# A change to a kernel

A Trainium2 kernel in raw Bass. Each change is traced through the code before it is run; then its result is given, and at the end why.

## The inputs

The reference program's inputs, by name, type and shape:

~~~text
L0_attn_x: float32 [8, 512, 128]
L0_attn_wq_w: float32 [128, 128]
L0_attn_wq_b: float32 [128]
L0_attn_wk_w: float32 [128, 128]
L0_attn_wk_b: float32 [128]
L0_attn_wv_w: float32 [128, 128]
L0_attn_wv_b: float32 [128]
L0_ffn_w1_w: float32 [512, 128]
L0_ffn_w1_s: float32 [512]
L0_ffn_w2_w: float32 [512, 128]
L0_ffn_w2_s: float32 [512]
L0_ffn_h1_w: float32 [512, 512]
L0_ffn_h1_s: float32 [512]
L0_ffn_h2_w: float32 [512, 512]
L0_ffn_h2_s: float32 [512]
L0_ffn_w3_w: float32 [128, 512]
L0_ffn_w3_s: float32 [128]
L1_attn_Wq: float32 [128, 128]
L1_attn_Wk: float32 [128, 128]
L1_attn_Wv: float32 [128, 128]
L1_attn_Wo: float32 [128, 128]
L1_ffn_w_gate: float32 [352, 128]
L1_ffn_w_up: float32 [352, 128]
L1_ffn_w_down: float32 [128, 352]
L2_attn_norm_w: float32 [128]
L2_attn_Wq: float32 [128, 128]
L2_attn_bq: float32 [128]
L2_attn_Wk: float32 [128, 128]
L2_attn_bk: float32 [128]
L2_attn_Wv: float32 [128, 128]
L2_attn_bv: float32 [128]
L2_attn_Wo: float32 [128, 128]
L2_attn_bo: float32 [128]
L2_ffn_wqkv: float32 [2, 128, 1536]
L2_ffn_q_scale: float32 [2, 64]
L2_ffn_k_scale: float32 [2, 64]
L2_ffn_wo: float32 [2, 512, 128]
L2_ffn_ln_g: float32 [2, 128]
L2_ffn_ln_b: float32 [2, 128]
L2_ffn_w1: float32 [2, 128, 682]
L2_ffn_b1: float32 [2, 682]
L2_ffn_w2: float32 [2, 341, 128]
L2_ffn_b2: float32 [2, 128]
L3_attn_Wk: float32 [32, 128]
L3_attn_Wv: float32 [32, 128]
L3_attn_Wq: float32 [32, 128]
L3_attn_Wo: float32 [128, 32]
L3_attn_ckw: float32 [32, 4]
L3_attn_ckb: float32 [32]
L3_attn_cvw: float32 [32, 4]
L3_attn_cvb: float32 [32]
L3_attn_cqw: float32 [32, 4]
L3_attn_cqb: float32 [32]
L3_attn_mW1: float32 [32, 32]
L3_attn_mW2: float32 [32, 32]
L3_attn_aW: float32 [32, 128]
L3_attn_ab: float32 [32]
L3_attn_eW: float32 [32, 128]
L3_attn_eb: float32 [32]
L3_attn_tW: float32 [32, 128]
L3_attn_tb: float32 [32]
L3_attn_norm_g: float32 [128]
L3_attn_gW: float32 [128, 128]
L3_attn_gb: float32 [128]
L3_ffn_w12: float32 [8, 512, 128]
L3_ffn_w3: float32 [8, 128, 256]
L3_ffn_gate_w: float32 [8, 128]
~~~

## The kernel

This version passes the check below. Parts that the changes do not touch are left out, as marked.

~~~python
from contextlib import ExitStack
import numpy as np
import concourse.bass as bass
from concourse import mybir
F32 = mybir.dt.float32
BF16 = mybir.dt.bfloat16
U32 = mybir.dt.uint32
U16 = mybir.dt.uint16
ALU = mybir.AluOpType
ACT = mybir.ActivationFunctionType
AX = mybir.AxisListType
P = 128
BATCH, T, D = 8, 512, 128
NT = T // P
H, HD = 16, 8
NG = H // 4
# ... lines 17 to 22 left out
E3, H3 = 8, 256
BELOW = 1.0 - 2.0 ** -22
# ... lines 25 to 31 stand in the diff
    def tick(self, ins):
        self.n += 1
        ins.then_inc(self.sem, 1)
    def wait(self):
        if self.n:
            self.eng.wait_ge(self.sem, self.n)
    def do(self, ins):
        self.tick(ins)
        self.wait()
class Kit:
    def __init__(self, nc, ctx):
        self.nc = nc
        self.pool = [ctx.enter_context(nc.semaphore(f"sig{i}")) for i in range(POOL)]
        self.saved = ctx.enter_context(nc.semaphore("parts_saved"))
        self.spread = [ctx.enter_context(nc.semaphore(f"quad_spread{g}")) for g in range(NG)]
        self.factor_stored = ctx.enter_context(nc.semaphore("factor_stored"))
        self.late_landed = ctx.enter_context(nc.semaphore("late_landed"))
        first = self.pool[0].num
        assert [s.num for s in self.pool + [self.saved] + self.spread + [self.factor_stored]] == list(
            range(first, first + POOL + NG + 2))
# ... lines 52 to 56 left out
def sbuf(nc, ctx, name, shape, dt=F32):
    NAMED[name] = NAMED.get(name, 0) + 1
    if NAMED[name] > 1:
        name = f"{name}_{NAMED[name]}"
    return ctx.enter_context(nc.sbuf_tensor(name, shape, dt))
def keep_busy(nc, K, bank, n):
    for _ in range(n):
        nc.tensor.matmul(K.ps[:, bank, :], K.identb[:, :], K.filler[:, :], start=True, stop=True)
# ... lines 65 to 71 left out
    ch.do(nc.vector.tensor_reduce(s, blocks(V), AX.X, ALU.max, apply_absolute_value=True))
# ... lines 73 to 110 left out
def prepare(nc, K, layer, beside=None, then=None, save=None):
# ... lines 112 to 114 left out
    beside = beside or Beside().start(nc)
# ... lines 116 to 121 left out
    with ExitStack() as tmp:
# ... lines 123 to 125 left out
        with nc.Block() as block:
# ... lines 127 to 232 left out
            def _(act):
# ... lines 234 to 241 left out
                for m, b in enumerate((bq, bk)):
                    act.wait_ge(projected, m + 1)
                    nc.scalar.activation(parts[:, m, 0, :], K.ps[:, 4 + m, :], ACT.Identity,
                                         bias=0.0 if b is None else b).then_inc(first, 1)
# ... lines 246 to 254 left out
def spread_loads(nc, K, engine, queries=True, keys=True):
# ... lines 256 to 268 left out
class Beside:
    BEFORE = 0
# ... lines 271 to 276 stand in the diff
    scalar = vector = gpsimd = tensor
    def run(self, work, step=1 << 20):
        while self.due.setdefault(id(work), -(1 << 10)) <= step:
            self.due[id(work)] = next(work, 1 << 30)
    def start(self, nc):
        self.due, self.started = {}, True
        self.on_tensor, self.on_scalar = self.tensor(nc.tensor), self.scalar(nc.scalar)
        self.on_vector, self.on_gpsimd = self.vector(nc.vector), self.gpsimd(nc.gpsimd)
        return self
def attention(nc, K, causal, wo=None, bo=None, combine=True, beside=None, after_store=False,
              waits_first=0, fetched=False, x_in=None, load=None, probs=None):
    (scored, reduced, turned, hi_ready, lo_ready, masked, rows, scored2, exped, weighed, oT_ready, oturned, vec,
     att_ready, att_turned, attT_ready, projected) = K.pool[0:17]
# ... lines 290 to 298 left out
    beside = beside or Beside()
    beside.first_read, beside.first_uses = reduced, PER * NG
    if not beside.started:
        beside.start(nc)
    scale = float(1.0 / np.sqrt(HD))
# ... lines 304 to 308 left out
        second = [2 * a, 2 * a + 1] if 0 <= a < 8 * NG else []
# ... lines 310 to 314 left out
        _, maxima, second, _, _ = at_step(s)
        uses += [("maxima", g) for g in maxima] + [("second", m) for m in second]
    place = {use: i for i, use in enumerate(uses)}
    def bank(*use):
        return 2 + place[use] % 3
    with ExitStack() as tmp:
# ... lines 321 to 325 left out
        with nc.Block() as block:
            @block.tensor
            def _(pe):
# ... lines 329 to 360 left out
                for s in range(STEPS):
# ... lines 362 to 369 left out
                    for g in back:
# ... lines 371 to 375 left out
                        if waits_first and second:
                            bank_read("second", second[0])
                            keep_busy(nc, K, bank("second", second[0]), 3)
                    for n, m in zip((first + [None, None])[0:2], (second + [None, None])[0:2]):
                        if n is not None:
                            first_scores(n)
                            if causal and beside.FILLERS_FROM <= s < LAG:
                                keep_busy(nc, K, 3, 2 if waits_first and n == first[0] and s else 1)
                        if m is not None:
                            second_scores(m)
                            if causal and s > 8 * NG + 1 and beside.KEEPS_BUSY:
                                keep_busy(nc, K, 0, 1)
# ... lines 388 to 394 stand in the diff
                            pe.wait_ge(exped, 4 * (q + 1))
                        if g and k == 0:
                            pe.wait_ge(att_ready, g)
                        q0 = k * P if causal else 0
                        for j in range(4):
                            mm = nc.tensor.matmul(K.ps[32 * j:32 * j + 32, 5, q0:T], K.v32[:, k, 4 * g + j, :],
# ... lines 401 to 406 stand in the diff
                beside.run(beside.on_tensor)
                if wo is not None:
                    pe.wait_ge(att_ready, NG)
# ... lines 410 to 416 left out
                    mm.then_inc(projected, 1)
                keep_busy(nc, K, 3, 8 if causal else 12)
            @block.scalar
            def _(act):
                for s in range(-beside.BEFORE, STEPS):
                    _, maxima, second, weigh, _ = at_step(s)
# ... lines 423 to 528 left out
        K.clear(spread=True)
# ... lines 530 to 533 left out
    def __init__(self, nc, K, ctx):
        self.nc, self.K = nc, K
        self.hid, self.gelu_done, self.out_done, self.g_in, self.g_ready, self.tanh_done = K.pool[24:30]
        self.h = K.region
        self.g = sbuf(nc, ctx, "hid_b", [P, 4, T])
        self.gate, self.half = K.g[:, :, :], self.g[:, 0, :].rearrange("p (t d) -> p t d", t=NT)
    def tensor(self, pe):
        nc, K = self.nc, self.K
# ... lines 542 to 561 left out
    def scalar(self, act):
        nc, K = self.nc, self.K
        for layer, (s, dst) in enumerate(((K.s0_h1, self.g), (K.s0_h2, self.h))):
            for c in range(4):
                n = 4 * layer + c
                yield (4 * n + 3) * self.LAST_STEP // 32
                act.wait_ge(self.hid, n + 1)
                nc.scalar.activation(dst[:, c, :], K.ps[:, 6 + n % 2, :], ACT.Gelu,
                                     scale=s[:, c:c + 1]).then_inc(self.gelu_done, 1)
        yield self.OUT_STEP + NT + 1
        act.wait_ge(self.g_in, 1)
        nc.scalar.activation(self.half, K.g[:, :, :], ACT.Tanh, scale=0.5).then_inc(self.tanh_done, 1)
    def vector(self, dve):
        nc, K = self.nc, self.K
# ... lines 576 to 584 left out
class Fp4Ffn(Beside):
# ... lines 586 to 591 left out
    def __init__(self, nc, K, ctx, early):
        self.nc, self.K = nc, K
        (self.vec, self.xq_ready, self.turned, self.xqT_ready, self.projected, self.silu_done, self.h_done,
         self.hq_ready, self.hturned, self.hT_ready, self.down, self.g_ready) = K.pool[24:36]
        self.tanh_done = K.pool[36]
        self.xq = early[:, 0, :].rearrange("p (t d) -> p t d", t=NT)
        flat = K.region[:, :, :].rearrange("p c t -> p (c t)")
        self.xqT = flat[:, 3 * T:4 * T]
        self.h = flat[:, 0:NT * I1].rearrange("p (t i) -> p t i", t=NT)
        self.hT = sbuf(nc, ctx, "h1T", [P, 3, T])
        self.scr = fp4_scratch(nc, ctx, NT * I1, self.hT[:, :, :].rearrange("p c t -> p (c t)"))
        self.half, self.gate = [self.hT[:, i, :].rearrange("p (t d) -> p t d", t=NT) for i in range(2)]
    def tensor(self, pe):
        nc, K = self.nc, self.K
# ... lines 606 to 610 left out
        for t in range(NT):
# ... lines 612 to 614 left out
            else:
                pe.wait_ge(self.h_done, t)
            nc.tensor.matmul(K.ps[:, 6, 0:I1], self.xqT[:, t * P:(t + 1) * P], K.w_gu[:, 0:I1],
                             start=True, stop=True)
            nc.tensor.matmul(K.ps[:, 7, 0:I1], self.xqT[:, t * P:(t + 1) * P], K.w_gu[:, I1:2 * I1],
                             start=True, stop=True).then_inc(self.projected, 1)
        for c in range(3):
# ... lines 622 to 628 stand in the diff
            for t in range(NT):
                mm = nc.tensor.transpose(K.ps[0:n, 6 + c % 2, t * P:(t + 1) * P], self.h[:, t, c * P:c * P + n],
                                         K.ident[:, :])
            mm.then_inc(self.hturned, 1)
        for t in range(NT):
            yield self.DOWN_STEP + t
            if t == 0:
                pe.wait_ge(self.hT_ready, 3)
# ... lines 637 to 642 left out
        nc, K = self.nc, self.K
# ... lines 644 to 659 left out
    def vector(self, dve):
        nc, K = self.nc, self.K
        ch = Chain(dve, self.vec)
# ... lines 663 to 681 left out
        nc.vector.engine_nop().then_inc(self.hq_ready, 1)
        yield self.DOWN_STEP + NT + 1
        dve.wait_ge(self.tanh_done, 1)
        nc.vector.scalar_tensor_tensor(self.gate, self.half, 1.0, K.ps[:, 7, :].rearrange("p (t d) -> p t d", t=NT),
                                       ALU.add, ALU.mult).then_inc(self.g_ready, 1)
class LateExperts(Beside):
    def __init__(self, nc, K, early):
        self.nc, self.K = nc, K
        (self.vec, self.up, self.silu_done, self.hid_ready, self.out_done, self.used, self.gate_projected,
# ... lines 691 to 697 stand in the diff
    ADD = -2.9, -1.2, 1
    GATE, GATE_READ, SCORES, DONE = -20, -8.5, -1, 8
    def tensor(self, pe):
        nc, K = self.nc, self.K
        def down(i):
            pe.wait_ge(self.hid_ready, 2 * i + 2)
            if i:
                pe.wait_ge(self.used, i)
            for t in range(NT):
                for c in range(2):
                    mm = nc.tensor.matmul(K.ps[:, 5, t * P:(t + 1) * P], self.h[:, i % 2, c, t * P:(t + 1) * P],
                                          K.w3_down[:, self.late[i], c, :], start=(c == 0), stop=(c == 1))
            mm.then_inc(self.out_done, 1)
# ... lines 711 to 737 left out
    def scalar(self, act):
        nc, K = self.nc, self.K
        for n in range(2 * len(self.late)):
            yield self.UP[n]
            act.wait_ge(self.up, n + 1)
            if n >= 2:
                act.wait_ge(self.hid_ready, n - 1)
            nc.scalar.activation(self.a[:, n % 2, :], K.ps[:, 2 * (n % 2), :], ACT.Silu).then_inc(self.silu_done, 1)
    def vector(self, dve):
        nc, K = self.nc, self.K
        ch = Chain(dve, self.vec)
        def add_out(i):
            dve.wait_ge(self.out_done, i + 1)
            for t in range(NT):
                add = nc.vector.scalar_tensor_tensor(
                    K.y_experts[:, t, :], K.ps[:, 5, t * P:(t + 1) * P],
                    K.pb[:, t, self.late[i]:self.late[i] + 1], K.y_experts[:, t, :], ALU.mult, ALU.add)
                if t < NT - 1:
                    ch.tick(add)
            add.then_inc(self.used, 1)
            dve.wait_ge(self.used, i + 1)
            ch.wait()
        for i in range(len(self.late)):
            for c in range(2):
                n = 2 * i + c
                yield self.HID[n]
                dve.wait_ge(self.silu_done, n + 1)
                if c == 0 and i >= 2:
                    dve.wait_ge(self.out_done, i - 1)
                nc.vector.tensor_tensor(self.h[:, i % 2, c, :], K.ps[:, 2 * (n % 2) + 1, :], self.a[:, n % 2, :],
                                        ALU.mult).then_inc(self.hid_ready, 1)
                if n == 3:
                    yield self.ADD[0]
                    add_out(0)
            if i == 0:
                yield self.GATE_READ
                dve.wait_ge(self.gate_projected, 1)
                nc.vector.tensor_tensor(K.g[:, :, :], K.ps[:, 4, :].rearrange("p (t d) -> p t d", t=NT),
                                        K.g3_b[:, :].unsqueeze(1).to_broadcast([P, NT, D]),
                                        ALU.add).then_inc(self.gate_read, 1)
        for i in range(1, len(self.late)):
            yield self.ADD[i]
            add_out(i)
    def gpsimd(self, pool):
        nc, K = self.nc, self.K
        yield self.ADD[-1] + 1
# ... lines 784 to 874 stand in the diff
        g = K.g[:, :, :].rearrange("p t d -> p (t d)")
        pool.wait_ge(self.y_halved, 2)
        nc.gpsimd.tensor_tensor(self.slots[0], self.slots[0], self.slots[1], ALU.mult).then_inc(self.multiplied, 1)
# ... lines 878 to 883 stand in the diff
    while any(d is not None for d in due):
        i = min((i for i, d in enumerate(due) if d is not None), key=lambda i: due[i])
        yield due[i]
        due[i] = next(works[i], None)
class Fp4ThenExperts(Fp4Ffn):
# ... lines 889 to 891 left out
    def __init__(self, nc, K, ctx, early):
        super().__init__(nc, K, ctx, early)
# ... lines 894 to 941 stand in the diff
                    sp.wait_ge(K.spread[g], 7 * 16)
        K.clear(spread=True, factor=False)
def copy_shifted(nc, K, turned, shifted, bank, turns=1):
    def scalar(act):
        act.wait_ge(turned, turns)
        nc.scalar.activation(K.shT[0:64, :], K.ps[0:64, bank, :], ACT.Identity).then_inc(shifted, 1)
    def vector(dve):
        nc.vector.memset(K.shT[64:128, 0:1], 0.0)
        dve.wait_ge(turned, turns)
        nc.vector.tensor_copy(K.shT[64:128, 1:T], K.ps[64:128, bank, 0:T - 1]).then_inc(shifted, 1)
# ... lines 952 to 954 left out
     qk_turned, copied, vec, added, k_added) = K.pool[0:14]
# ... lines 956 to 1022 left out
        ch = Chain(dve, vec)
# ... lines 1024 to 1072 left out
def local_attention(nc, K, L):
    (scored, lowered, exped, zeroed, summed, inverted, scaled, turned, copied, kept, weighed, oT_ready,
     projected) = K.pool[0:13]
    RING, UNITS, SPAN = 3, LH, P + WIN
    blocks = lambda u: (0, 3) if u == 0 else (3, 4)
    with ExitStack() as tmp:
# ... lines 1079 to 1083 left out
        with nc.Block() as block:
# ... lines 1085 to 1089 left out
            def _(pe):
# ... lines 1091 to 1138 left out
                def project(p):
# ... lines 1140 to 1142 left out
                                              K.w2_o[L][:, p, :], start=(p == 0 and t == 0), stop=(p == 3 and t == NT - 1))
                    if p == 3:
# ... lines 1145 to 1153 stand in the diff
                    if w >= 3 and w % 2:
                        project((w - 3) // 2)
                weigh(3)
                project(3)
                keep_busy(nc, K, 0, 5)
# ... lines 1159 to 1244 left out
class Glu(Beside):
# ... lines 1246 to 1249 left out
        self.nc, self.K, self.L = nc, K, L
# ... lines 1251 to 1262 left out
        nc, K, L = self.nc, self.K, self.L
# ... lines 1264 to 1301 left out
        nc, K, L = self.nc, self.K, self.L
        self.shift_dve(dve)
        ch = Chain(dve, self.vec)
# ... lines 1305 to 1332 left out
    def gpsimd(self, pool):
        nc, K = self.nc, self.K
        yield self.BACK_STEP
        pool.wait_ge(self.var_ready, 1)
        nc.gpsimd.tensor_tensor(K.rstd[:, 0:NT], K.var[:, 0:NT], K.neghalf[:, 0:NT],
                                ALU.pow).then_inc(self.rstd_ready, 1)
    def scalar(self, act):
        nc, K, L = self.nc, self.K, self.L
# ... lines 1341 to 1343 left out
        nc.scalar.activation(self.hnT[:, :], K.ps[:, self.turn_bank, :], ACT.Identity, scale=K.ln2_g[L][:, 0:1],
                             bias=K.ln2_b[L][:, 0:1]).then_inc(self.hnT_ready, 1)
        for c in range(3):
            yield self.UP_STEP + 2 * c + 1
            n = self.rows[c]
            act.wait_ge(self.up, c + 1)
            if c == 2:
                act.wait_ge(self.hid_ready, 1)
            nc.scalar.activation(self.gl[0:n, c % 2, :], K.ps[0:n, self.up_banks[c % len(self.up_banks)][1], :],
# ... lines 1353 to 1358 stand in the diff
    LATE = 2
    TILE_STEPS = ((17, 18, 19, 20, 22, 24, 25, 26, 27, 28), tuple(range(29, 39)), tuple(range(34, 44)),
                  tuple(range(39, 49)))
    def __init__(self, nc, K, ctx):
        super().__init__(nc, K, ctx, 0, False)
# ... lines 1364 to 1377 left out
        nc, K = self.nc, self.K
# ... lines 1379 to 1420 left out
        nc, K = self.nc, self.K
# ... lines 1422 to 1443 left out
        nc, K = self.nc, self.K
        ch = Chain(dve, self.vec2)
# ... lines 1446 to 1501 left out
        nc, K = self.nc, self.K
# ... lines 1503 to 1528 left out
    vec, var_ready, rstd_ready = K.pool[64:67]
    ch = Chain(dve, vec)
# ... lines 1531 to 1545 left out
class NextQkv(Beside):
    TURN, PROJECT, ADD, ROTATE, SUM, TURN_BACK, FIRST = 1, 3, (4, 5, 7, 8), 9, 11, 15, 15
    REST, SECOND, THIRD, GATES, GATED = 15, (17, 18), (19, 21), (20, 21, 26, 27), (22, 23, 27, 28)
    def __init__(self, nc, K, ctx, gate_landed=None):
        self.nc, self.K, self.gate_landed = nc, K, gate_landed
        (self.vec, self.turned, self.xnT_ready, self.projected, self.added, self.rotated, self.qk_turned, self.first,
         self.left, self.parts_ready, self.gate_up, self.silu_done, self.h_ready) = K.pool[38:51]
        self.xnT = sbuf(nc, ctx, "next_xnT", [P, T])
        self.qk = sbuf(nc, ctx, "qk", [P, NT, 2 * D])
        self.part = sbuf(nc, ctx, "qk_sin", [P, NT, 2 * D])
        self.rest = sbuf(nc, ctx, "rest", [P, 2, T])
        self.a = sbuf(nc, ctx, "silu_a", [P, 2, T])
        self.warm = sbuf(nc, ctx, "warm", [P, 1])
    def tensor(self, pe):
        nc, K = self.nc, self.K
# ... lines 1561 to 1589 left out
        nc, K = self.nc, self.K
# ... lines 1591 to 1610 left out
        nc, K = self.nc, self.K
        ch = Chain(dve, self.vec)
# ... lines 1613 to 1641 left out
        for step, gate, i in works:
# ... lines 1643 to 1656 left out
class LastGlu(Glu):
# ... lines 1658 to 1660 left out
    def __init__(self, nc, K, ctx):
        super().__init__(nc, K, ctx, 1, True)
        self.back_bank, self.turn_bank, self.up_banks = 6, 7, [(6, 7), (2, 3)]
class GatedNorm(Beside):
    GATE, NORM = 20, 24
    def __init__(self, nc, K, glu):
        self.nc, self.K, self.glu = nc, K, glu
        self.silu_done, self.vec, self.var_ready, self.rstd_ready, self.xn_ready, self.turned, self.evac = K.pool[0:7]
# ... lines 1669 to 1674 stand in the diff
        mm.then_inc(self.turned, 1)
    def scalar(self, act):
        nc, K = self.nc, self.K
        yield self.GATE
        act.wait_ge(self.glu.y_ready, 1)
        nc.scalar.activation(K.y[:, :, :], K.y[:, :, :], ACT.Silu).then_inc(self.silu_done, 1)
        yield self.NORM + 1
        act.wait_ge(self.turned, 1)
        nc.scalar.activation(K.xnT[:, :], K.ps[:, 7, :], ACT.Identity).then_inc(self.evac, 1)
    def vector(self, dve):
        nc, K = self.nc, self.K
        ch = Chain(dve, self.vec)
# ... lines 1687 to 1702 left out
    def gpsimd(self, pool):
        nc, K = self.nc, self.K
        yield self.GATE
        pool.wait_ge(self.var_ready, 1)
        nc.gpsimd.tensor_tensor(K.rstd[:, 0:NT], K.var[:, 0:NT], K.neghalf[:, 0:NT],
                                ALU.pow).then_inc(self.rstd_ready, 1)
def first_projections(nc, K):
    with ExitStack() as tmp:
        K.xr = sbuf(nc, tmp, "xr", [P, NT, D])
        K.parts = sbuf(nc, tmp, "parts", [P, 2, 3, T], BF16)
# ... lines 1713 to 1778 left out
def experts(nc, K, b):
    (gated, vec, e_in, e_done, h12, silu_done, hid_ready, out_done, used, top_read, projected, raw_ready, conv_ready,
     sig_done, abs_ready, exp_done, ln_done, aet_ready, stored, halved, sig_half) = K.pool[0:21]
    th = slice(64, 96)
    with ExitStack() as tmp:
# ... lines 1784 to 1787 left out
        ex = sbuf(nc, tmp, "ex", [P, NT])
        pr = sbuf(nc, tmp, "pr", [P, 2, NT])
        eq = sbuf(nc, tmp, "eq", [P, 2, NT, E3])
        pb, y = K.pb, K.y_experts
        a = sbuf(nc, tmp, "silu_a", [P, 2, T])
        h = sbuf(nc, tmp, "hid", [P, 2, 2, T])
        raw = sbuf(nc, tmp, "raw", [96, T + 3])
        conv = sbuf(nc, tmp, "conv", [96, T])
        aet = sbuf(nc, tmp, "aet", [96, T])
        zt = sbuf(nc, tmp, "zt", [96, T])
        za = sbuf(nc, tmp, "za", [96, T])
        bias = sbuf(nc, tmp, "bias_half", [64, 1])
        with nc.Block() as block:
            @block.tensor
            def _(pe):
                for t in range(NT):
# ... lines 1804 to 1812 stand in the diff
                        pe.wait_ge(used, e)
                    for t in range(NT):
                        for c in range(2):
                            mm = nc.tensor.matmul(K.ps[:, 7, t * P:(t + 1) * P], h[:, e % 2, c, t * P:(t + 1) * P],
                                                  K.w3_down[:, e, c, :], start=(c == 0), stop=(c == 1))
                    mm.then_inc(out_done, 1)
                for e in range(NOW):
                    for c in range(2):
                        n = 2 * e + c
                        if n >= 2:
                            pe.wait_ge(hid_ready, n - 1)
                        for m in range(2):
                            mm = nc.tensor.matmul(K.ps[:, 2 * (n % 2) + m, :],
                                                  K.w3_up[:, e, (2 * m + c) * P:(2 * m + c + 1) * P], K.xnT[:, :],
                                                  start=True, stop=True)
# ... lines 1828 to 1856 stand in the diff
                act.dma_start(K.kvq_d[b, :, :], conv[:, :]).then_inc(stored, 16)
                act.wait_ge(sig_done, 1)
                act.wait_ge(aet_ready, 1)
                act.dma_start(K.aet_d[b, :, :], aet[:, :]).then_inc(stored, 16)
            @block.vector
            def _(dve):
                ch = Chain(dve, vec)
                nc.vector.memset(raw[:, 0:3], 0.0)
                nc.vector.tensor_scalar(bias[:, :], K.b3_aet[0:64, 0:1], 0.5, None, ALU.mult).then_inc(halved, 1)
# ... lines 1866 to 1888 left out
                def add_out(e):
                    dve.wait_ge(out_done, e + 1)
                    for t in range(NT):
# ... lines 1892 to 1894 left out
                        else:
                            i = nc.vector.scalar_tensor_tensor(y[:, t, :], o, pb[:, t, e:e + 1], y[:, t, :],
                                                               ALU.mult, ALU.add)
                        if t < NT - 1:
                            ch.tick(i)
                    i.then_inc(used, 1)
# ... lines 1901 to 1915 stand in the diff
                    for k in {1: (1,), 2: (2, 3)}.get(e, ()):
                        i = nc.vector.scalar_tensor_tensor(conv[:, :], raw[:, k:k + T], K.conv_w[:, k:k + 1],
# ... lines 1918 to 1922 left out
                for e in range(NOW):
                    for c in range(2):
                        n = 2 * e + c
                        dve.wait_ge(silu_done, n + 1)
# ... lines 1927 to 1978 left out
        K = Kit(nc, ctx)
        K.ps = ctx.enter_context(nc.psum_tensor("banks", [P, 8, 512], F32))
        K.x_d = nc.dram_tensor("x_scratch", [BATCH, T, D], F32, kind="Internal").ap()
        K.fac_d = nc.dram_tensor("factor_scratch", [BATCH + 1, T, D], F32, kind="Internal").ap()
        K.parts_d = nc.dram_tensor("parts_scratch", [2, 3, H * HD, T], BF16, kind="Internal").ap()
        K.ones_d = nc.dram_tensor("ones_scratch", [2, H, T], BF16, kind="Internal").ap()
        K.kvq_d = nc.dram_tensor("kvq_scratch", [BATCH, 96, T], F32, kind="Internal").ap()
        K.aet_d = nc.dram_tensor("aet_scratch", [BATCH, 96, T], F32, kind="Internal").ap()
        def sb(name, shape, dt=F32, c=ctx):
            return sbuf(nc, c, name, shape, dt)
        K.ident = sb("ident", [P, P])
        K.neghalf = sb("neghalf", [P, 2 * NT * LH])
        K.stats = sb("stats", [P, NT, 6])
        K.mv = sb("mv", [P, NT, 2])
        K.var = sb("var", [P, 2 * NT])
        K.rstd = sb("rstd", [P, 2 * NT])
# ... lines 1995 to 2003 left out
    first, soon, late = [], [], []
# ... lines 2005 to 2012 left out
    K.w0_qkv = whole("w0_qkv", loads=soon)
    K.b0_qkv = whole("b0_qkv", bc=True, loads=soon)
    shared = sb("shared", [P, 11 * T])
    K.w0_h1, K.w0_h2 = [shared[:, 4 * T * i:4 * T * (i + 1)].rearrange("p (k n) -> p k n", n=T) for i in range(2)]
    K.w0_1, K.w0_2 = shared[:, 8 * T:9 * T], shared[:, 9 * T:10 * T]
    K.w0_3 = shared[:, 10 * T:11 * T].rearrange("p (k n) -> p k n", n=D)
    K.w0_loads = [(K.w0_1, A["w0_1"][:, :]), (K.w0_2, A["w0_2"][:, :])] + [
        (t, A[n][:, :, :]) for t, n in ((K.w0_h1, "w0_h1"), (K.w0_h2, "w0_h2"), (K.w0_3, "w0_3"))]
    soon.extend(K.w0_loads)
    K.late_qT, K.late_kT = K.w0_h1, K.w0_h2
    late_v = [shared[:, (8 + t) * T:(9 + t) * T] for t in range(NT - 1)]
    K.s0_1, K.s0_2, K.s0_h1, K.s0_h2 = [whole(n, loads=soon) for n in ("s0_1", "s0_2", "s0_h1", "s0_h2")]
    K.s0_3 = whole("s0_3", bc=True, loads=soon)
    K.w1_q, K.w1_k, K.w1_v, K.w1_o = [whole(n) for n in ("w1_q", "w1_k", "w1_v", "w1_o")]
    K.w_gu = sb("w_gu", [P, 2 * I1])
    K.w_down = sb("w_down", [P, 3, D])
    K.w2_q, K.w2_k, K.w2_v, K.w2_ao = [whole(n) for n in ("w2_q", "w2_k", "w2_v", "w2_ao")]
    K.b2_q, K.b2_k = whole("b2_q"), whole("b2_k")
    K.rmsw_col = whole("rmsw_col", A["rmsw"].unsqueeze(1))
    K.b2_v, K.b2_ao, K.rmsw = [whole(n, bc=True) for n in ("b2_v", "b2_ao", "rmsw")]
    K.w2_qkv, K.w2_o, K.w2_up, K.w2_down, K.b2_up, K.b2_down, K.ln2_g, K.ln2_b = [], [], [], [], [], [], [], []
# ... lines 2034 to 2046 left out
    K.w3_up, K.w3_down, K.w3_gate, K.w3_kvq, K.w3_aet, K.w3_g = [
        whole(n) for n in ("w3_up", "w3_down", "w3_gate", "w3_kvq", "w3_aet", "w3_g")]
    K.g3_b, K.norm3 = whole("g3_b", bc=True), whole("norm3", bc=True)
# ... lines 2050 to 2820 left out
~~~

## The check

Each version is built for the chip and then run in the instruction-level simulator with its race detector on. The run must end, and the outputs must be finite and agree with the reference within bounds. A version can fail by a data race, a semaphore race, a deadlock, NaN or inf, wrong values, a read of memory that it has not written, or a refusal by the build. The simulator fills memory that was never written with NaN and refuses most reads of bytes that still belong to an earlier tile. The race detector takes semaphore waits and drains, with what follows from them, as order. Queue order serves between TensorE's matmuls and transposes, except in the row-tile case below; on another engine it does not order a compute instruction's write after an earlier compute instruction's read, whatever the distance. It also counts as data races, when nothing orders them, two engines on one PSUM bank and 32-partition quadrant, reads included; two matmuls from different row tiles of one tiling mode into one bank and quadrant; and two Pool instructions in which different Q7 cores both read or both write the same 16 partitions, the cores being counted from each operand's start partition. A wait on an engine's compute instruction covers its earlier compute instructions. Most reads of SBUF or PSUM bytes last written under another tensor's name are refused, padding included.

## Change 1, to the kernel above

~~~diff
--- before.py
+++ after.py
@@ -25,7 +25,7 @@
 NOW = 3
 TAIL = 2
 NCH = T // CH
-POOL = 68
+POOL = 72
 class Chain:
     def __init__(self, eng, sem):
         self.eng, self.sem, self.n = eng, sem, 0
@@ -271,6 +271,7 @@
     KEEPS_BUSY = True
     FILLERS_FROM = 0
     FILLED = {}
+    LAST_FILLERS = None
     started = False
     def tensor(self, pe):
         return iter(())
@@ -388,7 +389,10 @@
                     for q in weigh:
                         g, k = divmod(q, NT)
                         if waits_first and q == 4 * NG - 1:
-                            keep_busy(nc, K, 0, 4)
+                            keep_busy(nc, K, 0, 6)
+                        if beside.LAST_FILLERS and q == 4 * NG - 1:
+                            pe.wait_ge(exped, 4 * q + 2)
+                            keep_busy(nc, K, bank("second", 4 * q + 1), beside.LAST_FILLERS[0])
                         if causal:
                             pe.wait_ge(masked, q + 1)
                         else:
@@ -401,6 +405,8 @@
                                                   probs[:, 4 * (q % QUADS) + j, q0:T], start=(k == 0),
                                                   stop=(k == NT - 1), tile_position=(0, 32 * j))
                         mm.then_inc(weighed, 1)
+                        if beside.LAST_FILLERS and q == 4 * NG - 1:
+                            keep_busy(nc, K, bank("second", 4 * q + 1), beside.LAST_FILLERS[1])
                     if s in beside.FILLED:
                         keep_busy(nc, K, *beside.FILLED[s])
                     beside.run(beside.on_tensor, s)
@@ -622,7 +628,7 @@
             yield self.TURN_STEP + c
             if c == 0:
                 pe.wait_ge(self.hq_ready, 1)
-                pe.wait_ge(self.tail.hid_ready, 1)
+                pe.wait_ge(self.middle.scaled, NT)
             if c == 2:
                 pe.wait_ge(self.hT_ready, 1)
             n = min(P, I1 - c * P)
@@ -691,7 +697,7 @@
          self.gate_read, self.normed) = K.pool[52:60] + K.pool[61:62]
         self.a = early[:, 1:3, :]
         self.h = early[:, 3:7, :].rearrange("p (e c) t -> p e c t", c=2)
-        self.late = range(NOW + TAIL, E3)
+        self.late = range(E3 - len(self.DOWN), E3)
     UP = -22, -21, -10, -10, -4.5, -2.5
     DOWN = -9, -2, 1
     HID = -9.6, -9.6, -7.5, -5.5, -2.5, -1.5
@@ -784,91 +790,146 @@
         pool.wait_ge(self.gate_read, 1)
         nc.gpsimd.tensor_tensor(K.g[:, :, :], K.g[:, :, :], K.norm3[:, :].unsqueeze(1).to_broadcast([P, NT, D]),
                                 ALU.mult).then_inc(self.normed, 1)
-class TailExperts(Beside):
-    UP, TANH, HID = (28, 33, 37, 40), (29, 34, 38, 41), (34, 35, 39, 42)
-    DOWN, ADD, DONE = (39.6, 44), (43, 45), 46
-    def __init__(self, nc, K, slots, banks, free=None):
-        self.nc, self.K, self.slots, self.banks, self.free = nc, K, slots, banks, free
-        (self.vec, self.up, self.tanh_done, self.hid_ready, self.out_done, self.used, self.y_halved) = K.pool[17:24]
-        self.multiplied, self.added, self.f_ready = K.pool[65:68]
-        self.experts = range(NOW, NOW + TAIL)
+class AllLateExperts(LateExperts):
+    UP, HID = range(2 * (E3 - NOW)), range(2 * (E3 - NOW))
+    DOWN = ADD = range(E3 - NOW)
+    def __init__(self, nc, K, early):
+        super().__init__(nc, K, early)
+        self.y_done, self.f_ready = K.pool[62:64]
+    def scalar(self, act):
+        yield from super().scalar(act)
+        nc, K = self.nc, self.K
+        act.wait_ge(self.used, len(self.late))
+        nc.scalar.activation(K.y_experts[:, :, :], K.y_experts[:, :, :], ACT.Silu).then_inc(self.y_done, 1)
+    def gpsimd(self, pool):
+        yield from super().gpsimd(pool)
+        nc, K = self.nc, self.K
+        pool.wait_ge(self.normed, 1)
+        pool.wait_ge(self.y_done, 1)
+        nc.gpsimd.tensor_tensor(K.g[:, :, :], K.g[:, :, :], K.y_experts[:, :, :], ALU.mult).then_inc(self.f_ready, 1)
+class MiddleExpert(Beside):
+    EXPERT = NOW
+    UP, READ = ((1.5, 2.5), (7.5, 9.5)), (5, 11)
+    PRODUCTS, DOWN, OUT = (5, 11), (14.5, 16.5, 18.5, 20.5), 23
+    def __init__(self, nc, K, slots):
+        self.nc, self.K = nc, K
+        self.h, self.gate, self.value = slots[0:2], slots[2], slots[3]
+        (self.up, self.read, self.silu_done, self.hid_ready, self.out_done, self.scaled, self.used) = K.pool[17:24]
     def tensor(self, pe):
         nc, K = self.nc, self.K
-        def up(i, c):
-            n = TAIL * i + c
-            if self.free:
-                self.free(pe, n)
-            same = [m for m in range(n) if self.banks[m] == self.banks[n]]
-            if same:
-                pe.wait_ge(self.hid_ready, same[-1] + 1)
+        for c in range(2):
             for m in range(2):
-                mm = nc.tensor.matmul(K.ps[:, self.banks[n][m], :],
-                                      K.w3_up[:, self.experts[i], (2 * m + c) * P:(2 * m + c + 1) * P], K.xnT[:, :],
-                                      start=True, stop=True)
-            mm.then_inc(self.up, 1)
-        def down(i):
-            pe.wait_ge(self.hid_ready, 2 * i + 2)
-            if i:
-                pe.wait_ge(self.used, i)
-            elif self.free:
-                self.free(pe, "down")
-            for t in range(NT):
-                for c in range(2):
-                    mm = nc.tensor.matmul(K.ps[:, 6, t * P:(t + 1) * P], self.slots[2 * i + c][:, t * P:(t + 1) * P],
-                                          K.w3_down[:, self.experts[i], c, :], start=(c == 0), stop=(c == 1))
-            mm.then_inc(self.out_done, 1)
-        yield self.UP[0]
-        up(0, 0)
-        yield self.UP[1]
-        up(0, 1)
-        yield self.UP[2]
-        up(1, 0)
-        yield self.DOWN[0]
-        down(0)
-        yield self.UP[3]
-        up(1, 1)
-        yield self.DOWN[1]
-        down(1)
+                yield self.UP[c][m]
+                if c == 0 and m == 0:
+                    pe.wait_ge(self.h_done, NT)
+                if c and m == 0:
+                    pe.wait_ge(self.read, 3)
+                nc.tensor.matmul(K.ps[:, 6 + m, :], K.w3_up[:, self.EXPERT, (2 * m + c) * P:(2 * m + c + 1) * P],
+                                 K.xnT[:, :], start=True, stop=True).then_inc(self.up, 1)
+        for t in range(NT):
+            yield self.DOWN[t]
+            if t == 0:
+                pe.wait_ge(self.read, 6)
+                pe.wait_ge(self.hid_ready, 2)
+            for c in range(2):
+                mm = nc.tensor.matmul(K.ps[:, 6, t * P:(t + 1) * P], self.h[c][:, t * P:(t + 1) * P],
+                                      K.w3_down[:, self.EXPERT, c, :], start=(c == 0), stop=(c == 1))
+        mm.then_inc(self.out_done, 1)
     def scalar(self, act):
         nc, K = self.nc, self.K
-        for n in range(2 * TAIL):
-            yield self.TANH[n]
-            act.wait_ge(self.up, n + 1)
-            if n == 0 and self.free:
+        for c in range(2):
+            yield self.READ[c]
+            if c == 0:
                 act.wait_ge(K.saved, 32)
-            nc.scalar.activation(self.slots[n], K.ps[:, self.banks[n][0], :], ACT.Tanh,
-                                 scale=0.5).then_inc(self.tanh_done, 1)
+            else:
+                act.wait_ge(self.hid_ready, 1)
+            act.wait_ge(self.up, 2 * c + 2)
+            nc.scalar.activation(self.h[c], K.ps[:, 6, :], ACT.Tanh, scale=0.5).then_inc(self.read, 1)
+            nc.scalar.activation(self.gate, K.ps[:, 6, :], ACT.Identity, scale=0.5).then_inc(self.read, 1)
+            nc.scalar.activation(self.value, K.ps[:, 7, :], ACT.Identity).then_inc(self.read, 1)
+        yield self.OUT
+        act.wait_ge(self.out_done, 1)
+        for t in range(NT):
+            nc.scalar.activation(self.gate[:, t * D:(t + 1) * D], K.ps[:, 6, t * P:(t + 1) * P], ACT.Identity,
+                                 scale=K.pb[:, t, self.EXPERT:self.EXPERT + 1]).then_inc(self.scaled, 1)
+    def gpsimd(self, pool):
+        nc, K = self.nc, self.K
+        for c in range(2):
+            yield self.PRODUCTS[c]
+            pool.wait_ge(self.read, 3 * c + 3)
+            nc.gpsimd.tensor_tensor(self.h[c], self.h[c], self.gate, ALU.mult).then_inc(self.silu_done, 1)
+            pool.wait_ge(self.silu_done, 3 * c + 1)
+            nc.gpsimd.tensor_tensor(self.h[c], self.h[c], self.gate, ALU.add).then_inc(self.silu_done, 1)
+            pool.wait_ge(self.silu_done, 3 * c + 2)
+            nc.gpsimd.tensor_tensor(self.h[c], self.h[c], self.value, ALU.mult).then_inc(self.hid_ready, 1)
+            if c == 0:
+                pool.wait_ge(self.hid_ready, 1)
+                pool.engine_nop().then_inc(self.silu_done, 1)
+        yield self.OUT + 1
+        pool.wait_ge(self.scaled, NT)
+        pool.wait_ge(self.first_added, len(range(NOW + TAIL, E3)))
+        y = K.y_experts[:, :, :].rearrange("p t d -> p (t d)")
+        nc.gpsimd.tensor_tensor(y, y, self.gate, ALU.add).then_inc(self.used, 1)
+class TailExpert(Beside):
+    EXPERT = NOW + 1
+    UP, HID = ((32.2, 33.5), (36.2, 37.2)), (35, 39)
+    DOWN, ADD, DONE = (40.2, 41.2, 42.2, 43.2), 44.5, 45
+    def __init__(self, nc, K, slots):
+        self.nc, self.K = nc, K
+        self.slots = slots
+        (self.up, self.out_done, self.y_halved, self.vec, self.tanh_done, self.hid_ready, self.used,
+         self.multiplied, self.added, self.f_ready) = K.pool[62:72]
+    def tensor(self, pe):
+        nc, K = self.nc, self.K
+        for c in range(2):
+            for m in range(2):
+                yield self.UP[c][m]
+                if c == 0 and m == 0:
+                    pe.wait_ge(self.ffn.first_read, self.ffn.first_uses)
+                if c and m == 0:
+                    pe.wait_ge(self.hid_ready, 1)
+                nc.tensor.matmul(K.ps[:, m, :], K.w3_up[:, self.EXPERT, (2 * m + c) * P:(2 * m + c + 1) * P],
+                                 K.xnT[:, :], start=True, stop=True).then_inc(self.up, 1)
+        for t in range(NT):
+            yield self.DOWN[t]
+            if t == 0:
+                pe.wait_ge(self.hid_ready, 2)
+                pe.wait_ge(self.hT_ready, 3)
+            for c in range(2):
+                mm = nc.tensor.matmul(K.ps[:, 6, t * P:(t + 1) * P], self.slots[c][:, t * P:(t + 1) * P],
+                                      K.w3_down[:, self.EXPERT, c, :], start=(c == 0), stop=(c == 1))
+        mm.then_inc(self.out_done, 1)
+    def scalar(self, act):
+        nc, K = self.nc, self.K
+        for c in range(2):
+            yield self.HID[c]
+            act.wait_ge(self.up, 2 * c + 2)
+            nc.scalar.activation(self.slots[c], K.ps[:, 0, :], ACT.Tanh, scale=0.5).then_inc(self.tanh_done, 1)
         yield self.DONE
-        act.wait_ge(self.used, TAIL)
+        act.wait_ge(self.used, 1)
         y = K.y_experts[:, :, :].rearrange("p t d -> p (t d)")
         nc.scalar.activation(self.slots[0], y, ACT.Tanh, scale=0.5).then_inc(self.y_halved, 1)
         nc.scalar.activation(self.slots[1], y, ACT.Identity, scale=0.5).then_inc(self.y_halved, 1)
     def vector(self, dve):
         nc, K = self.nc, self.K
         ch = Chain(dve, self.vec)
-        def hidden(n):
-            dve.wait_ge(self.tanh_done, n + 1)
-            ch.do(nc.vector.scalar_tensor_tensor(self.slots[n], self.slots[n], 1.0, K.ps[:, self.banks[n][0], :],
-                                                 ALU.add, ALU.mult))
-            nc.vector.scalar_tensor_tensor(self.slots[n], self.slots[n], 0.5, K.ps[:, self.banks[n][1], :],
-                                           ALU.mult, ALU.mult).then_inc(self.hid_ready, 1)
-        def add_out(i):
-            dve.wait_ge(self.out_done, i + 1)
-            for t in range(NT):
-                add = nc.vector.scalar_tensor_tensor(
-                    K.y_experts[:, t, :], K.ps[:, 6, t * P:(t + 1) * P],
-                    K.pb[:, t, self.experts[i]:self.experts[i] + 1], K.y_experts[:, t, :], ALU.mult, ALU.add)
-                if t < NT - 1:
-                    ch.tick(add)
-            add.then_inc(self.used, 1)
-            dve.wait_ge(self.used, i + 1)
-            ch.wait()
-        for n in range(2 * TAIL):
-            yield self.HID[n]
-            hidden(n)
-        for i in range(TAIL):
-            yield self.ADD[i]
-            add_out(i)
+        for c in range(2):
+            yield self.HID[c]
+            dve.wait_ge(self.tanh_done, c + 1)
+            ch.do(nc.vector.scalar_tensor_tensor(self.slots[c], self.slots[c], 1.0, K.ps[:, 0, :], ALU.add, ALU.mult))
+            nc.vector.scalar_tensor_tensor(self.slots[c], self.slots[c], 0.5, K.ps[:, 1, :], ALU.mult,
+                                           ALU.mult).then_inc(self.hid_ready, 1)
+        yield self.ADD
+        dve.wait_ge(self.out_done, 1)
+        dve.wait_ge(self.middle_used, 1)
+        for t in range(NT):
+            add = nc.vector.scalar_tensor_tensor(
+                K.y_experts[:, t, :], K.ps[:, 6, t * P:(t + 1) * P], K.pb[:, t, self.EXPERT:self.EXPERT + 1],
+                K.y_experts[:, t, :], ALU.mult, ALU.add)
+            if t < NT - 1:
+                ch.tick(add)
+        ch.wait()
+        add.then_inc(self.used, 1)
     def gpsimd(self, pool):
         nc, K = self.nc, self.K
         yield self.DONE
@@ -878,6 +939,7 @@
         pool.wait_ge(self.multiplied, 1)
         nc.gpsimd.tensor_tensor(self.slots[0], self.slots[0], self.slots[1], ALU.add).then_inc(self.added, 1)
         pool.wait_ge(self.added, 1)
+        pool.wait_ge(self.factor_normed, 1)
         nc.gpsimd.tensor_tensor(g, g, self.slots[0], ALU.mult).then_inc(self.f_ready, 1)
 def merged(*works):
     due = [next(w, None) for w in works]
@@ -894,48 +956,38 @@
         self.experts = LateExperts(nc, K, early)
         parts = K.parts[:, :, :, :].rearrange("p m i t -> p (m i t)").bitcast(F32)
         slots = [parts[:, i * T:(i + 1) * T] for i in range(3)] + [self.xqT]
-        def free(pe, use):
-            if use == 0:
-                pe.wait_ge(self.h_done, NT)
-            elif use == 1:
-                pe.wait_ge(self.first_read, self.first_uses)
-            elif use == "down":
-                pe.wait_ge(self.hT_ready, 3)
-        self.tail = TailExperts(nc, K, slots, ((6, 7), (0, 1), (0, 1), (0, 1)), free)
+        self.middle, self.tail = MiddleExpert(nc, K, slots), TailExpert(nc, K, slots)
+        self.middle.h_done, self.middle.first_added = self.h_done, self.experts.used
+        self.tail.hT_ready, self.tail.middle_used = self.hT_ready, self.middle.used
+        self.tail.factor_normed, self.tail.ffn = self.experts.normed, self
     def tensor(self, pe):
-        yield from merged(super().tensor(pe), self.experts.tensor(pe), self.tail.tensor(pe))
+        yield from merged(super().tensor(pe), self.experts.tensor(pe), self.middle.tensor(pe), self.tail.tensor(pe))
     def scalar(self, act):
-        yield from merged(super().scalar(act), self.experts.scalar(act), self.tail.scalar(act))
+        yield from merged(super().scalar(act), self.experts.scalar(act), self.middle.scalar(act),
+                          self.tail.scalar(act))
     def vector(self, dve):
         yield from merged(super().vector(dve), self.experts.vector(dve), self.tail.vector(dve))
     def gpsimd(self, pool):
-        yield from merged(self.experts.gpsimd(pool), self.tail.gpsimd(pool))
+        yield from merged(self.experts.gpsimd(pool), self.middle.gpsimd(pool), self.tail.gpsimd(pool))
 def last_experts(nc, K):
     with ExitStack() as tmp:
-        early = sbuf(nc, tmp, "early", [P, 7, T])
-        late = LateExperts(nc, K, early).start(nc)
-        tail = TailExperts(nc, K, [early[:, i, :] for i in range(3, 7)], ((0, 1), (2, 3), (0, 1), (2, 3))).start(nc)
+        work = AllLateExperts(nc, K, sbuf(nc, tmp, "early", [P, 7, T])).start(nc)
         with nc.Block() as block:
             @block.tensor
             def _(pe):
-                late.run(late.on_tensor)
-                tail.run(tail.on_tensor)
+                work.run(work.on_tensor)
             @block.scalar
             def _(act):
-                late.run(late.on_scalar)
-                tail.run(tail.on_scalar)
+                work.run(work.on_scalar)
             @block.vector
             def _(dve):
-                late.run(late.on_vector)
-                tail.run(tail.on_vector)
+                work.run(work.on_vector)
             @block.gpsimd
             def _(pool):
-                late.run(late.on_gpsimd)
-                pool.wait_ge(late.normed, 1)
-                tail.run(tail.on_gpsimd)
+                work.run(work.on_gpsimd)
             @block.sync
             def _(sp):
-                sp.wait_ge(tail.f_ready, 1)
+                sp.wait_ge(work.f_ready, 1)
                 sp.dma_start(K.fac_d[BATCH, :, :].rearrange("(t p) d -> p t d", p=P),
                              K.g[:, :, :]).then_inc(K.factor_stored, 16)
                 for g in range(NG):
@@ -1145,9 +1197,12 @@
                         mm.then_inc(projected, 1)
                 scores(0)
                 scores(1)
+                keep_busy(nc, K, 7, 4)
                 for w in range(UNITS):
                     if w + 2 < UNITS:
                         scores(w + 2)
+                    if w == 0:
+                        keep_busy(nc, K, 7, 5)
                     turn(w)
                     if w >= 2 and w % 2 == 0:
                         weigh(w // 2 - 1)
@@ -1353,6 +1408,7 @@
                                  ACT.Gelu, bias=K.b2_up[L][0:n, 3 + c:4 + c]).then_inc(self.gelu_done, 1)
 class GluThenQkv(Glu):
     KEEPS_BUSY = False
+    LAST_FILLERS = 5, 7
     BACK_STEP, NORM_STEP, TURN_STEP, UP_STEP, DOWN_STEP, Y_STEP = 0, 1, 2, 3, 10, 15
     TURN_FILLERS = 10
     BANKS = ((6, 7), (6, 7), (0, 1), (6, 7))
@@ -1669,6 +1725,7 @@
     def tensor(self, pe):
         nc, K = self.nc, self.K
         yield self.NORM + 1
+        keep_busy(nc, K, 7, 12)
         for t in range(NT):
             pe.wait_ge(self.xn_ready, t + 1)
             mm = nc.tensor.transpose(K.ps[:, 7, t * P:(t + 1) * P], K.y[:, t, :], K.ident[:, :])
@@ -1804,9 +1861,6 @@
                     mm = nc.tensor.matmul(K.ps[:, 6, t * E3:(t + 1) * E3], K.xnT[:, t * P:(t + 1) * P],
                                           K.w3_gate[:, :], start=True, stop=True)
                 mm.then_inc(gated, 1)
-                nc.tensor.matmul(K.ps[0:96, 4, :], K.w3_kvq[:, :], K.xnT[:, :], start=True, stop=True)
-                nc.tensor.matmul(K.ps[0:96, 5, :], K.w3_aet[:, :], K.xnT[:, :],
-                                 start=True, stop=True).then_inc(projected, 1)
                 def down(e):
                     pe.wait_ge(hid_ready, 2 * e + 2)
                     if e:
@@ -1828,29 +1882,31 @@
                         mm.then_inc(h12, 1)
                     if e:
                         down(e - 1)
+                    else:
+                        nc.tensor.matmul(K.ps[0:96, 4, :], K.w3_kvq[:, :], K.xnT[:, :], start=True, stop=True)
+                        nc.tensor.matmul(K.ps[0:96, 5, :], K.w3_aet[:, :], K.xnT[:, :],
+                                         start=True, stop=True).then_inc(projected, 1)
                 down(NOW - 1)
-                keep_busy(nc, K, 0, 14)
+                keep_busy(nc, K, 0, 8)
             @block.scalar
             def _(act):
+                act.wait_ge(e_in, 1)
+                nc.scalar.activation(ex[:, :], ex[:, :], ACT.Exp).then_inc(e_done, 1)
                 for n in range(2 * NOW):
-                    if n == 2:
-                        act.wait_ge(projected, 1)
-                        nc.scalar.activation(raw[:, 3:T + 3], K.ps[0:96, 4, :], ACT.Identity).then_inc(raw_ready, 1)
-                    if n == 3:
-                        act.wait_ge(halved, 1)
-                        nc.scalar.activation(aet[0:64, :], K.ps[0:64, 5, :], ACT.Tanh, bias=bias[0:64, 0:1],
-                                             scale=0.5).then_inc(sig_half, 1)
-                    if n == 4:
-                        act.wait_ge(abs_ready, 1)
-                        nc.scalar.activation(za[th, :], za[th, :], ACT.Exp, scale=-1.0).then_inc(exp_done, 1)
                     act.wait_ge(h12, n + 1)
                     if n >= 2:
                         act.wait_ge(hid_ready, n - 1)
                     nc.scalar.activation(a[:, n % 2, :], K.ps[:, 2 * (n % 2), :], ACT.Tanh,
                                          scale=0.5).then_inc(silu_done, 1)
-                    if n == 0:
-                        act.wait_ge(e_in, 1)
-                        nc.scalar.activation(ex[:, :], ex[:, :], ACT.Exp).then_inc(e_done, 1)
+                    if n == 1:
+                        act.wait_ge(projected, 1)
+                        nc.scalar.activation(raw[:, 3:T + 3], K.ps[0:96, 4, :], ACT.Identity).then_inc(raw_ready, 1)
+                        act.wait_ge(halved, 1)
+                        nc.scalar.activation(aet[0:64, :], K.ps[0:64, 5, :], ACT.Tanh, bias=bias[0:64, 0:1],
+                                             scale=0.5).then_inc(sig_half, 1)
+                    if n == 3:
+                        act.wait_ge(abs_ready, 1)
+                        nc.scalar.activation(za[th, :], za[th, :], ACT.Exp, scale=-1.0).then_inc(exp_done, 1)
                 act.wait_ge(exp_done, 1)
                 nc.scalar.activation(za[th, :], za[th, :], ACT.Ln, bias=1.0).then_inc(ln_done, 1)
                 act.wait_ge(conv_ready, 1)
@@ -1901,15 +1957,15 @@
                     dve.wait_ge(used, e + 1)
                     ch.wait()
                 def memory_part(e):
-                    if e == 1:
+                    if e == 0:
                         dve.wait_ge(projected, 1)
                         ch.do(nc.vector.tensor_scalar(zt[th, :], K.ps[64:96, 5, :], K.b3_aet[th, 0:1], None, ALU.add))
                         nc.vector.scalar_tensor_tensor(za[th, :], zt[th, :], -1.0, zt[th, :], ALU.mult,
                                                        ALU.max).then_inc(abs_ready, 1)
+                    if e == 1:
                         dve.wait_ge(raw_ready, 1)
                         ch.do(nc.vector.tensor_scalar(conv[:, :], raw[:, 0:T], K.conv_w[:, 0:1], K.conv_b[:, 0:1],
                                                       ALU.mult, ALU.add))
-                    if e == 2:
                         dve.wait_ge(sig_half, 1)
                         nc.vector.tensor_scalar(aet[0:64, :], aet[0:64, :], 0.5, 0.5, ALU.mult,
                                                 ALU.add).then_inc(sig_done, 1)
~~~

### Trace

1. The hunks in order.
 - `POOL` goes from 68 to 72 semaphores; `LAST_FILLERS = None` is added to `Beside`.
 - `attention`: six fillers in bank 0 instead of four; with `LAST_FILLERS`, a wait on `exped` and fillers in `bank("second", 4 * q + 1)` before and after the last weighing.
 - `Fp4Ffn.tensor`: the wait before its transposes becomes `middle.scaled` ≥ NT.
 - `LateExperts.late` becomes `range(E3 - len(self.DOWN), E3)`.
 - `TailExperts` is replaced by `AllLateExperts` (pool 62:64), `MiddleExpert` (pool 17:24, banks 6 and 7) and `TailExpert` (pool 62:72, banks 0, 1 and 6). The last factor multiply also waits on `factor_normed`.
 - `Fp4ThenExperts` builds and merges the two new classes.
 - `last_experts` runs a single `AllLateExperts`.
 - `local_attention` and `GatedNorm` get fillers in bank 7; `GluThenQkv` sets `LAST_FILLERS`.
 - `experts` moves the memory projections, activations and vector parts to earlier places.

2. Semaphore tuples. `K.pool[17:24]` has 7 entries and `MiddleExpert` unpacks up, read, silu_done, hid_ready, out_done, scaled, used: 7. `K.pool[62:72]` has 10 and `TailExpert` unpacks 10, the highest index being 71 with `POOL = 72`. `AllLateExperts` takes 62 and 63, beside the nine of 52:60 + 61:62. None overlaps within one `Beside`. The total printed is 72 + 1 + 4 + 2 = 79, below 256.

3. `self.late`. For `LateExperts`, `DOWN = -9, -2, 1` has length 3, so `late = range(5, 8)`, the same as `range(NOW + TAIL, E3)` with 3 + 2. For `AllLateExperts`, `DOWN = range(E3 - NOW)` has length 5, so `late = range(3, 8)`: five experts. `UP` and `HID` have ten entries and `ADD` five, so the indexing in the inherited `scalar` and `vector` stays in range.

4. Does the inherited vector work, written when `late` held three experts, still run with five? Of the engine methods `AllLateExperts` overrides only `scalar` and `gpsimd`, so `LateExperts.tensor` with its `down` and `LateExperts.vector` with its `add_out` serve. The relevant lines are:
 - PE: `if i: pe.wait_ge(self.used, i)` in `down(i)`, ending in `mm.then_inc(self.out_done, 1)`.
 - DVE: `if c == 0 and i >= 2: dve.wait_ge(self.out_done, i - 1)` before the hidden product.
 - DVE: `if n == 3: ... add_out(0)`, and only after the whole product loop `for i in range(1, len(self.late)): ... add_out(i)`.

 First trips: n = 0 and 1 write `h[:, 0]`, the gate is read, then n = 2 and 3 write `h[:, 1]`. After n = 3, `add_out(0)` waits for `out_done` ≥ 1, which `down(0)` gives without a `used` wait. `used` becomes 1.

 Middle trips: n = 4 (i = 2) waits for `out_done` ≥ 1, already met. n = 6 (i = 3) waits for `out_done` ≥ 2; `down(1)` needs `used` ≥ 1, which holds, and `hid_ready` ≥ 4, which holds. So `out_done` can reach 2.

 Last trips: n = 8 (i = 4, c = 0) waits for `out_done` ≥ 3. The third increment is the end of `down(2)`, whose matmuls stand behind `pe.wait_ge(self.used, 2)`. The second increment of `used` comes from `add_out(1)`, which stands behind the full product loop on the vector queue. VectorE's queue is strict FIFO, as the Trainium skill's TensorE page states. Thus the vector engine waits at n = 8 for TensorE, and TensorE waits in `down(2)` for an add behind n = 8.

5. Could another line raise `used` or `out_done`? `used` of `LateExperts` is incremented only in `add_out`; `AllLateExperts.scalar` merely waits for `used` ≥ 5. In the printed code `out_done` is incremented in `down`. The `yield` steps cannot interleave the adds, since the generator yields them in program order, and `last_experts` drains it with `work.run(work.on_vector)`. The lines of `LateExperts.tensor` that order the calls are left out, but `down(2)` cannot complete earlier in any order, because its wait is inside `down`. With the old three experts the largest wait was i = 2, `out_done` ≥ 1, so no cycle arose. With five the cycle is closed.

6. Does `Fp4ThenExperts` meet the same cycle? It still uses plain `LateExperts` with three entries in `DOWN`, so i reaches only 2 and the wait is for 1. That instance does not hang by this route. The cycle lies in `last_experts`, which handles the final batch.

7. `MiddleExpert` counts. `read` rises by three for each c, to 6; the second up waits for 3 and `down` for 6. `silu_done` goes 1, 2, 3 (the nop) for c = 0, then 4, 5; the waits are `3 * c + 1` and `3 * c + 2`, that is 1, 2 and 4, 5. `hid_ready` ends at 2. Rewriting `gate` and `value` on ScalarE at c = 1 follows `act.wait_ge(self.hid_ready, 1)`, after GpSimd's last read of both. Pool operands are SBUF only: `h`, `gate`, `value` and `y`. The Pool add to `y` waits for `scaled` = 4 and the three late adds. These counts agree.

8. `TailExpert` counts. `ch.do` runs twice and three ticks follow, so `ch.wait()` is for 5, ticks that precede the last add and do not depend on it. `add.then_inc(self.used, 1)` then attaches to the last add, as `tick` also attaches after the fact. `dve.wait_ge(self.middle_used, 1)` orders Pool's write of `y` before the adds. The second up waits for `hid_ready` ≥ 1, after both readers of banks 0 and 1. No fault shows here.

9. `Fp4Ffn` transposes into bank 6 now wait for `middle.scaled` ≥ 4, which covers ScalarE's four reads of that bank. `TailExpert` then waits for `hT_ready` ≥ 3 before using bank 6.

10. `experts`: the memory matmuls follow the two ups of e = 0, and ScalarE's reads of banks 4 and 5 wait on `projected`. At n = 1, after the `Tanh` into `a`, it stalls only for `projected` and `halved`; `halved` is issued at the start of the vector block. `abs_ready` at n = 3 comes from `memory_part(0)`, whose call site is left out. The reads of bank 5 by ScalarE on partitions 0:64 and VectorE on 64:96 are in different quadrants.

11. The fillers in `local_attention`, in `GatedNorm` and at the last weighing rest on bank use in left-out lines, so a bank conflict there cannot be excluded, though none is shown. The cycle of step 4 needs no unlucky timing: at n = 8 of `last_experts` every schedule stops with `out_done` at 2 and `used` at 1. The forecast is a deadlock.

Verdict before the run: it deadlocks (chance of passing: 3 in 100).

### Result

The version deadlocked.

~~~text
DeadlockException: Deadlock detected!
simulate(): machine quiescent with 41 timeline(s) still parked — deadlock:
  Core 0: ACT waits for PE, PE waits for DVE, DVE waits for ACT.
  The program has branches, so an instruction said to be still to come may never run.
  Core 0: ACT is stuck at I-5
~~~

## Trying a fix

Step 4 found it: `add_out(1)` queued too late in `last_experts`. DVE reaches `silu_done` ≥ 9 first, hence "DVE waits for ACT"; ACT waits for `up` ≥ 9, likely behind `down(2)` on PE, which waits for DVE. I-5 identifies no line. Each add must follow the next expert's products.

~~~diff
--- before.py
+++ after.py
@@ -773,7 +773,7 @@
                 nc.vector.tensor_tensor(self.h[:, i % 2, c, :], K.ps[:, 2 * (n % 2) + 1, :], self.a[:, n % 2, :],
                                         ALU.mult).then_inc(self.hid_ready, 1)
-                if n == 3:
-                    yield self.ADD[0]
-                    add_out(0)
+                if i and c:
+                    yield self.ADD[i - 1]
+                    add_out(i - 1)
             if i == 0:
                 yield self.GATE_READ
@@ -782,7 +782,6 @@
                                         K.g3_b[:, :].unsqueeze(1).to_broadcast([P, NT, D]),
                                         ALU.add).then_inc(self.gate_read, 1)
-        for i in range(1, len(self.late)):
-            yield self.ADD[i]
-            add_out(i)
+        yield self.ADD[-1]
+        add_out(len(self.late) - 1)
     def gpsimd(self, pool):
         nc, K = self.nc, self.K
~~~

Adds 0 to 3 now follow n = 3, 5, 7 and 9, and add 4 ends the queue, so `used` reaches 2 before n = 8 and `down(2)` can run. With three experts the order of adds is unchanged. The risk is the left-out order of ups and downs on PE, which must place `down(i - 1)` before anything needing its add, and a race or bank conflict in the new fillers or experts that the deadlock hid. Chance of passing: 83 in 100.

The patched version passed the check.

The run confirms that the deadlock is gone, on the simulator and not on a chip. Moving adds 1 and 2 between products cures the cycle and gives up nothing of the change; add 3 stood after n = 9 before the patch too; the three-expert add order stays.

"Each add must follow the next expert's products" is too strong: n = 8 asks for `out_done` ≥ 3, so of the adds only `add_out(0)` and `add_out(1)` have to precede it. The place "behind `down(2)`" was a guess at left-out lines.

## Why change 1 failed

The deciding rule is that VectorE's queue is strict FIFO, from the Trainium skill's TensorE page; the counts come from the code. Before the change the product loop ended at i = 2, whose `out_done` ≥ 1 needs only `down(0)`, and that takes no `used` wait. So the adds left behind the loop held up nothing inside it. A chip would hang too (not run).

The trace in hindsight. The forecast was right, and step 4 decided it: `down(2)` needs `used` ≥ 2 while `add_out(1)` lies behind n = 8.

Step 4 is false in one link: "the vector engine waits at n = 8 for TensorE". The message has DVE waiting for ACT, and the wait on `silu_done`, which stands before the `out_done` wait, was passed over. Step 11 says "at n = 8 of `last_experts` every schedule stops", while the trip at which it stopped is not shown and rests on the left-out call order.

Step 1 is false where it has `experts` move the memory projections to an earlier place: the diff takes them from before the ups to behind those of e = 0, as step 10 says. Nor do all the other parts move: the copy into `raw` and the `Exp` over `za` keep their place in ScalarE's order, and the first product into `conv` stays in `memory_part(1)`. None of this has a part in the deadlock. Step 3's count of five holds, and so does step 6. The patched version, with the same fillers and the same new classes, settles the doubts of steps 10 and 11 for the simulator.

To carry over. When a subclass lengthens a list that an inherited pipeline walks, run each engine's waits for the new last trips, and check that whatever raises an awaited semaphore does not itself depend on an instruction queued behind that wait.
